# A change to a kernel

A Trainium2 kernel in Tile for eight cores. Each change is traced through the code before it is run; then its result is given, and at the end why.

## The inputs

From the reference program:

~~~python
kernel_name = 'mk_seq_postln_d1_jaxref_r4_96a1fb'
_drawn_inputs = setup_float32
def setup_float32(seed: int=0):
    np.random.seed(seed)
    _w = jnp.asarray
    def _L0_attn_setup():
        import jax, jax.numpy as jnp
        import numpy as np
        B, T, D, H = (4, 512, 256, 16)
        HD = D // H
        NEG = -np.finfo(np.float32).max
        key = jax.random.key(0)
        ks = jax.random.split(key, 9)
        s = 1.0 / np.sqrt(D)
        return {'x': jax.random.normal(ks[0], (B, T, D), jnp.float32), 'wq': jax.random.normal(ks[1], (D, D), jnp.float32) * s, 'bq': jax.random.normal(ks[2], (D,), jnp.float32) * 0.02, 'wk': jax.random.normal(ks[3], (D, D), jnp.float32) * s, 'bk': jax.random.normal(ks[4], (D,), jnp.float32) * 0.02, 'wv': jax.random.normal(ks[5], (D, D), jnp.float32) * s, 'bv': jax.random.normal(ks[6], (D,), jnp.float32) * 0.02, 'wo': jax.random.normal(ks[7], (D, D), jnp.float32) * s, 'bo': jax.random.normal(ks[8], (D,), jnp.float32) * 0.02}
    _L0_attn_in = _L0_attn_setup()
    def _L0_ffn_setup():
        import jax, jax.numpy as jnp
        import numpy as np
        D_MODEL = 256
        D_FF = 1024
        NUM_EXPERTS = 8
        B, N = (16, 256)
        key = jax.random.key(0)
        ks = jax.random.split(key, 7)
        s_in = 1.0 / np.sqrt(D_MODEL)
        s_ff = 1.0 / np.sqrt(D_FF)
        return {'x': jax.random.normal(ks[0], (B, N, D_MODEL), dtype=jnp.float32), 'Wr': jax.random.uniform(ks[1], (D_MODEL, NUM_EXPERTS), jnp.float32, -s_in, s_in), 'br': jax.random.uniform(ks[2], (NUM_EXPERTS,), jnp.float32, -s_in, s_in), 'W1': jax.random.uniform(ks[3], (NUM_EXPERTS, D_MODEL, D_FF), jnp.float32, -s_in, s_in), 'b1': jax.random.uniform(ks[4], (NUM_EXPERTS, D_FF), jnp.float32, -s_in, s_in), 'W2': jax.random.uniform(ks[5], (NUM_EXPERTS, D_FF, D_MODEL), jnp.float32, -s_ff, s_ff), 'b2': jax.random.uniform(ks[6], (NUM_EXPERTS, D_MODEL), jnp.float32, -s_ff, s_ff)}
    _L0_ffn_in = _L0_ffn_setup()
    _d = {'L0_attn_x': _L0_attn_in['x'], 'L0_attn_wq': _L0_attn_in['wq'], 'L0_attn_bq': _L0_attn_in['bq'], 'L0_attn_wk': _L0_attn_in['wk'], 'L0_attn_bk': _L0_attn_in['bk'], 'L0_attn_wv': _L0_attn_in['wv'], 'L0_attn_bv': _L0_attn_in['bv'], 'L0_attn_wo': _L0_attn_in['wo'], 'L0_attn_bo': _L0_attn_in['bo'], 'L0_ffn_Wr': _L0_ffn_in['Wr'], 'L0_ffn_br': _L0_ffn_in['br'], 'L0_ffn_W1': _L0_ffn_in['W1'], 'L0_ffn_b1': _L0_ffn_in['b1'], 'L0_ffn_W2': _L0_ffn_in['W2'], 'L0_ffn_b2': _L0_ffn_in['b2']}
    _x0 = _d['L0_attn_x']
    _d['L0_attn_x'] = jax.random.normal(jax.random.fold_in(jax.random.key(0), 1), (4, 1024, 256), dtype=_x0.dtype)
    del _x0
    return _d
def setup_float32(seed=0):
    import zlib
    import numpy as np
    out = dict(_drawn_inputs(seed))
    spreads = {}
    factors = {'L0_attn_bq': 8.0,
     'L0_attn_bk': 64.0,
     'L0_attn_bo': 2.962,
     'L0_ffn_b1': 4.001,
     'L0_ffn_b2': 3.171,
     'L0_attn_bv': 2.737}
    for name, (base, spread) in spreads.items():
        noise = np.random.default_rng([zlib.crc32(name.encode()), seed]).standard_normal(out[name].shape)
        drawn = base * np.exp(spread * noise) if base else spread * noise
        out[name] = jnp.asarray(drawn.astype(out[name].dtype))
    for name, factor in factors.items():
        out[name] = (out[name] * factor).astype(out[name].dtype)
    return out
def setup_inputs():
    return {k: jnp.asarray(v).astype(jnp.bfloat16) for k, v in setup_float32(0).items()}
~~~

## The kernel

This version passes the check below.

~~~python
import concourse.bass as bass
from concourse import mybir
from concourse.libnrt import get_dma_mask_from_physical, logical_to_physical_core_id, PhysicalAddress
from concourse.masks import make_identity
BF = mybir.dt.bfloat16
F32 = mybir.dt.float32
I32 = mybir.dt.int32
U32 = mybir.dt.uint32
ACT = mybir.ActivationFunctionType
ALU = mybir.AluOpType
ET = mybir.EngineType
EPS = 1e-5
GROUP = [list(range(8))]
def input_shard_spec():
    return {"L0_attn_x": (("core_a", "core_b"), None, None)}
def _route(arm, target):
    rp = logical_to_physical_core_id(target, arm.node_id_4)
    pa = PhysicalAddress.from_phys(rp, arm.node_id_4)
    return pa, get_dma_mask_from_physical(arm.pa.phys, rp)
def kernel(tc, ins, outs):
    nc = tc.nc
    out = outs[0]
    V, S, G, PE = nc.vector, nc.scalar, nc.gpsimd, nc.tensor
    x = ins["L0_attn_x"]
    with tc.sbuf_pool(name="sb", bufs=1) as sb, tc.sbuf_pool(name="wk", bufs=2) as wk, \
            tc.psum_pool(name="ps", bufs=1) as ps:
        xn = sb.tile([128, 8, 256], BF, name="xn")
        wq = sb.tile([128, 2, 256], BF, name="wq")
        wkk = sb.tile([128, 2, 256], BF, name="wkk")
        wv = sb.tile([128, 2, 256], BF, name="wv")
        wo = sb.tile([128, 2, 256], BF, name="wo")
        brow = sb.tile([6, 128], BF, name="brow")
        b1row = sb.tile([64, 128], BF, name="b1row")
        bo = sb.tile([1, 256], BF, name="bo")
        b2 = sb.tile([128, 8, 256], BF, name="b2")
        br = sb.tile([1, 8], BF, name="br")
        wr = sb.tile([128, 2, 8], BF, name="wr")
        xo = sb.tile([128, 4, 256], BF, name="xo")
        w1 = sb.tile([128, 8, 2, 1024], BF, name="w1")
        w2 = sb.tile([128, 8, 8, 256], BF, name="w2")
        xv = x[0].rearrange("(n p) d -> p n d", p=128)
        def wview(nm):
            return ins[nm].rearrange("(k p) f -> p k f", p=128)
        wz = sb.tile([128, 512], BF, name="wz")
        ident = sb.tile([128, 128], BF, name="ident")
        V.memset(ident[:], 0.0)
        V.memset(wz[:], 0.0)
        make_identity(nc, ident[:], nomemset=True)
        V.memset(b2[:], 0.0)
        nc.sync.dma_start(out=xn[:, 0:2], in_=xv[:, 0:2])
        S.dma_start(out=wq[:], in_=wview("L0_attn_wq"))
        nc.sync.dma_start(out=wkk[:], in_=wview("L0_attn_wk"))
        for i, nm in enumerate(("L0_attn_bq", "L0_attn_bk", "L0_attn_bv")):
            S.dma_start(out=brow[2 * i:2 * i + 2, :], in_=ins[nm].rearrange("(m p) -> m p", p=128))
        nc.sync.dma_start(out=xn[:, 2:4], in_=xv[:, 2:4])
        S.dma_start(out=wv[:], in_=wview("L0_attn_wv"))
        for t in range(2, 4):
            nc.sync.dma_start(out=xn[:, 2 * t:2 * t + 2], in_=xv[:, 2 * t:2 * t + 2])
        par_sp = nc.sync.partition_id() % 2
        nc.sync.dma_start(out=wo[:], in_=wview("L0_attn_wo"))
        nc.sync.dma_start(
            out=xo[:].rearrange("p n (o d) -> p n o d", o=1),
            in_=x[0].rearrange("(n p two) d -> p n two d", p=128, two=2)[:, :, bass.ds(par_sp, 1), :])
        nc.sync.dma_start(out=bo[:], in_=ins["L0_attn_bo"].rearrange("(o f) -> o f", o=1))
        nc.sync.dma_start(out=wr[:], in_=ins["L0_ffn_Wr"].rearrange("(k p) f -> p k f", p=128))
        nc.sync.dma_start(out=br[:], in_=ins["L0_ffn_br"].rearrange("(o f) -> o f", o=1))
        nc.sync.dma_start(out=b2[0:1], in_=ins["L0_ffn_b2"].rearrange("(o e) f -> o e f", o=1))
        nc.sync.dma_start(out=b1row[:], in_=ins["L0_ffn_b1"].rearrange("e (f p) -> (e f) p", p=128))
        for e in range(8):
            nc.sync.dma_start(out=w1[:, e], in_=ins["L0_ffn_W1"][e].rearrange("(k p) f -> p k f", p=128))
            nc.sync.dma_start(out=w2[:, e], in_=ins["L0_ffn_W2"][e].rearrange("(k p) f -> p k f", p=128))
        warm = sb.tile([1, 1], F32, name="warm")
        V.memset(warm[:], 0.0)
        S.activation(warm[:], warm[:], ACT.Exp)
        qmask = sb.tile([128, 2], F32, name="qmask")
        V.memset(qmask[:], 1.0)
        for a in range(4):
            G.affine_select(out=qmask[32 * a:32 * a + 32, 0:1], in_=qmask[32 * a:32 * a + 32, 0:1], pattern=[[0, 1]],
                            compare_op=ALU.is_ge, fill=0.0, base=15, channel_multiplier=-1)
            G.affine_select(out=qmask[32 * a:32 * a + 32, 1:2], in_=qmask[32 * a:32 * a + 32, 1:2], pattern=[[0, 1]],
                            compare_op=ALU.is_ge, fill=0.0, base=-16, channel_multiplier=1)
        m2 = sb.tile([128, 2, 64], BF, name="m2")
        V.memset(m2[:], 1.0)
        for c in range(2):
            G.affine_select(out=m2[0:64, c], in_=m2[0:64, c], pattern=[[1, 64]], compare_op=ALU.is_ge, fill=0.0,
                            base=0, channel_multiplier=-1)
            G.affine_select(out=m2[64:128, c], in_=m2[64:128, c], pattern=[[1, 64]], compare_op=ALU.is_ge, fill=0.0,
                            base=-(1 - c), channel_multiplier=-1)
        par_g = G.partition_id() % 2
        mask = sb.tile([128, 2, 64], BF, name="mask")
        for r in range(2):
            G.tensor_copy(mask[:, r:r + 1, :], m2[:, bass.ds(par_g, 1), :])
        ones = sb.tile([128, 1], BF, name="ones")
        V.memset(ones[:], 1.0)
        onesr = sb.tile([128, 128], BF, name="onesr")
        G.memset(onesr[:], 0.0)
        G.memset(onesr[0:1, :], 1.0)
        epst = sb.tile([128, 1], F32, name="epst")
        V.memset(epst[:], EPS)
        NP = 4
        pbuf = []
        for i in range(NP):
            pb = sb.tile([128, 2, 2, 1024], BF, name=f"pb{i}")
            V.memset(pb[:, :, :, 0:64], 0.0)
            pbuf.append(pb)
        va = []
        for t in range(4):
            v_ = sb.tile([128, 2, 16, 17], BF, name=f"va{t}")
            V.memset(v_[:, :, :, 16:17], 1.0)
            va.append(v_)
        rc = sb.tile([1, 8], F32, name="rc")
        V.memset(rc[:], 0.0)
        ev_t = [sb.tile([128, 8, 256], BF, name=f"every{t}") for t in range(4)]
        wrf = sb.tile([128, 2, 8], F32, name="wrf")
        brh = sb.tile([1, 8], F32, name="brh")
        def bank(k, dt=F32):
            n = 512 if dt == F32 else 1024
            return ps.tile([128, n], dt, name=f"bank{k}", tag=f"bank{k}{n}", bufs=1, offset=2048 * k)
        def mi(dt=F32):
            return bank(6, dt)
        def obank():
            return bank(7)
        scn = [0]
        def sct():
            k = scn[0] % 3
            scn[0] += 1
            return ps.tile([128, 2, 512], F32, name=f"sc{k}", tag=f"sc{k}", bufs=1, offset=4096 * k)
        wb = obank()
        for _ in range(5):
            PE.matmul(wb[:], lhsT=wz[:, 0:128], rhs=wz[:], start=True, stop=True)
        par_pe = PE.partition_id() % 2
        bcol = sb.tile([128, 6], F32, name="bcol")
        xT = [sb.tile([128, 2, 2, 2, 64], BF, name=f"xT{t}") for t in range(4)]
        kT = [sb.tile([128, 2, 256], BF, name=f"kT{t}") for t in range(4)]
        qT = [sb.tile([128, 2, 2, 128], BF, name=f"qT{t}") for t in range(4)]
        def ch_x(t, p, act=False):
            for kt in range(2):
                for b in range(2):
                    c = (kt * 2 + b) * 128
                    PE.transpose(p[:, c:c + 128], xn[:, 2 * t + b, kt * 128:kt * 128 + 128], ident[:])
            for kt in range(2):
                src = p[:, kt * 256:kt * 256 + 256].rearrange("p (b i two) -> p b two i", b=2, two=2)
                (S.copy if act else V.tensor_copy)(xT[t][:, kt], src)
        def ch_q(t, p, ms=(0, 1)):
            for m in ms:
                for kt in range(2):
                    PE.matmul(p[:, m * 128:m * 128 + 128], lhsT=wq[:, kt, m * 128:m * 128 + 128],
                              rhs=xT[t][:, kt, :, bass.ds(par_pe, 1), :].rearrange("p b o i -> p b (o i)"),
                              start=kt == 0, stop=kt == 1)
            for m in ms:
                V.scalar_tensor_tensor(
                    qT[t][:, m], p[:, m * 128:m * 128 + 128].unsqueeze(1).to_broadcast([128, 2, 128]), bcol[:, m:m + 1],
                    qmask[:].unsqueeze(2).to_broadcast([128, 2, 128]), op0=ALU.add, op1=ALU.mult)
        def ch_k(t, p, act=False, ms=(0, 1)):
            for m in ms:
                for kt in range(2):
                    PE.matmul(p[:, m * 256:m * 256 + 256], lhsT=wkk[:, kt, m * 128:m * 128 + 128],
                              rhs=xT[t][:, kt].rearrange("p b two i -> p (b two i)"), start=kt == 0, stop=kt == 1)
            if act:
                for m in ms:
                    S.activation(kT[t][:, m], p[:, m * 256:m * 256 + 256], ACT.Identity, bias=bcol[:, 2 + m:3 + m])
            else:
                V.tensor_tensor(kT[t][:], p[:, 0:512].rearrange("p (m k) -> p m k", m=2),
                                bcol[:, 2:4].unsqueeze(2).to_broadcast([128, 2, 256]), op=ALU.add)
        def ch_v(t, p):
            for b in range(2):
                for kt in range(2):
                    PE.matmul(p[:, b * 256:b * 256 + 256], lhsT=xT[t][:, kt, b].rearrange("p two i -> p (two i)"),
                              rhs=wv[:, kt], start=kt == 0, stop=kt == 1)
            V.tensor_copy(va[t][:, :, :, 0:16], p[:, 0:512].rearrange("p (b h d) -> p b h d", b=2, h=16))
        def s_piece(dst, t, u, g, s, k):
            m, rg = u // 2, 2 * (u % 2) + g
            rows = slice(32 * rg, 32 * rg + 32)
            q = qT[t][rows, m, s, 64:128] if k == 2 * t + 1 else qT[t][rows, m, s, 0:128]
            PE.matmul(dst, lhsT=kT[k // 2][rows, m, (k % 2) * 128:(k % 2) * 128 + 128], rhs=q, start=True, stop=True,
                      tile_position=(32 * rg, 0))
        def units(t):
            d = [2 * t + 1, 2 * t]
            rest = list(range(2 * t))
            if t == 0:
                return [[(0, d), (1, d)]]
            if t == 1:
                return [[(s, d + rest)] for s in range(2)]
            if t == 2:
                return [[(0, d), (1, d)], [(0, rest)], [(1, rest)]]
            return [[(0, d + rest[:2])], [(0, rest[2:])], [(1, d + rest[:2])], [(1, rest[2:])]]
        def poff(t, k):
            return 64 if k == 2 * t + 1 else 128 if k == 2 * t else 256 + 128 * k
        def unit(t, u, pb, un):
            sp = sct()
            col = 0
            segs = []
            for s, blks in un:
                c0 = col
                for k in blks:
                    w = 64 if k == 2 * t + 1 else 128
                    for g in range(2):
                        s_piece(sp[:, g, col:col + w], t, u, g, s, k)
                    col += w
                segs.append((s, col - c0, poff(t, blks[0])))
            s, w, o = segs[0]
            n = len(segs)
            if n == 2:
                S.activation(pb[:, :, :, o:o + w], sp[:, :, 0:2 * w].rearrange("p g (s w) -> p g s w", s=2),
                             ACT.Exp, scale=0.25)
            else:
                S.activation(pb[:, :, s, o:o + w], sp[:, :, 0:w], ACT.Exp, scale=0.25)
            if un[0][1][0] == 2 * t + 1:
                tgt = pb[:, :, s:s + n, 64:192]
                V.tensor_tensor(tgt, tgt, mask[:].rearrange("p a b -> p (a b)").unsqueeze(1).unsqueeze(1)
                                .to_broadcast([128, 2, n, 128]), op=ALU.mult)
        def pv(t, u, s, pb, o):
            for g in range(2):
                h = 8 * (u // 2) + 2 * (2 * (u % 2) + g) + s
                blks = [2 * t + 1, 2 * t] + list(range(2 * t))
                for i, k in enumerate(blks):
                    off = 0 if k == 2 * t + 1 else poff(t, k)
                    PE.matmul(o[:, h, :], lhsT=pb[:, g, s, off:off + 128], rhs=va[k // 2][:, k % 2, h, :],
                              start=i == 0, stop=i == len(blks) - 1)
        bop = sb.tile([128, 256], BF, name="bop")
        G.memset(bop[:], 0.0)
        bvb = sb.tile([128, 2], BF, name="bvb")
        x1 = [sb.tile([128, 256], BF, name=f"x1_{t}") for t in range(4)]
        x1T = sb.tile([128, 2, 512], BF, name="x1T")
        c012 = sb.tile([128, 2], F32, name="c012")
        c3 = sb.tile([128, 2], F32, name="c3")
        b1T = sb.tile([128, 64], F32, name="b1T")
        def rstd_dve(var):
            nv = wk.tile([128, 1], F32, name="nv")
            V.tensor_scalar(nv[:], var, scalar1=EPS, scalar2=-0.5, op0=ALU.add, op1=ALU.mult)
            ve = wk.tile([128, 1], F32, name="ve")
            V.tensor_scalar(ve[:], var, scalar1=EPS, scalar2=None, op0=ALU.add)
            y = wk.tile([128, 1], F32, name="y")
            V.tensor_scalar(y[:].bitcast(I32), ve[:].bitcast(I32), scalar1=-0.5, scalar2=float(0x5f3759df),
                            op0=ALU.mult, op1=ALU.add)
            a = wk.tile([128, 1], F32, name="a")
            for _ in range(3):
                V.scalar_tensor_tensor(a[:], y[:], nv[:], y[:], op0=ALU.mult, op1=ALU.mult)
                V.scalar_tensor_tensor(y[:], a[:], 1.5, y[:], op0=ALU.add, op1=ALU.mult)
            return y
        def rstd_act(var):
            sd = wk.tile([128, 1], F32, name="sd")
            S.activation(sd[:], var, ACT.Sqrt, bias=epst[:])
            y = wk.tile([128, 1], F32, name="yy")
            V.reciprocal(y[:], sd[:])
            return y
        def stats(y_ps):
            st = wk.tile([128, 6], F32, name="st")
            V.bn_stats(out=st[:], in_=y_ps)
            mv = wk.tile([128, 2], F32, name="mv")
            V.bn_aggr(out=mv[:], in_=st[:])
            return mv
        def scale_shift(dst, src, mv, r):
            V.tensor_scalar(dst, src, scalar1=mv[:, 0:1], scalar2=r[:], op0=ALU.subtract, op1=ALU.mult)
        def p_bo():
            p = mi()
            for kt in range(2):
                PE.matmul(p[0:1, 0:256], lhsT=bvb[:, kt:kt + 1], rhs=wo[:, kt], start=kt == 0, stop=False)
            PE.matmul(p[0:1, 0:256], lhsT=ones[0:1, :], rhs=bo[:], start=False, stop=True)
            V.tensor_copy(bop[0:1, :], p[0:1, 0:256])
        def p_b1():
            p = mi(BF)
            PE.transpose(p[:, 0:64], b1row[:], ident[0:64, 0:64])
            V.tensor_copy(b1T[:], p[:, 0:64])
        at_ = {}
        def p_norm(t, o):
            rec = wk.tile([128, 16], F32, name="rec")
            V.reciprocal(rec[:], o[:, :, 16])
            at = wk.tile([128, 16, 16], BF, name="at")
            V.tensor_tensor(at[:], o[:, :, 0:16], rec[:].unsqueeze(2).to_broadcast([128, 16, 16]), op=ALU.mult)
            at_[t] = at
        def p_at(t):
            p = mi(BF)
            at = at_[t]
            for kt in range(2):
                PE.transpose(p[:, kt * 128:kt * 128 + 128], at[:, 8 * kt:8 * kt + 8, :].rearrange("p h d -> p (h d)"),
                             ident[:])
            aT = wk.tile([128, 2, 128], BF, name="aT")
            V.tensor_copy(aT[:].rearrange("p a b -> p (a b)"), p[:, 0:256])
            at_[t] = aT
        def spin(k):
            w = bank(2)
            for _ in range(k):
                PE.matmul(w[:], lhsT=wz[:, 0:128], rhs=wz[:], start=True, stop=True)
        def p_y(t, last):
            y = mi()
            PE.matmul(y[:, 0:256], lhsT=ident[:], rhs=xo[:, t], start=True, stop=False)
            PE.matmul(y[:, 0:256], lhsT=onesr[:], rhs=bop[:], start=False, stop=False)
            for kt in range(2):
                PE.matmul(y[:, 0:256], lhsT=at_[t][:, kt], rhs=wo[:, kt], start=False, stop=kt == 1)
            if last:
                spin(4)
                mv = stats(y[:, 0:256])
                scale_shift(x1[t][:], y[:, 0:256], mv, rstd_act(mv[:, 1:2]))
            else:
                ys = wk.tile([128, 256], F32, name="ys")
                V.tensor_copy(ys[:], y[:, 0:256])
                mv = stats(ys[:])
                scale_shift(x1[t][:], ys[:], mv, rstd_dve(mv[:, 1:2]))
        def p_cx(t, last):
            p = mi()
            pb = p[:].bitcast(BF)
            for kt in range(2):
                PE.matmul(p[:, 256 + kt:257 + kt], lhsT=x1[t][:, kt * 128:kt * 128 + 128], rhs=ones[:], start=True, stop=True)
            if last:
                V.tensor_copy(c3[:], p[:, 256:258])
                p = bank(0, BF)
                pb = p[:]
            for kt in range(2):
                PE.transpose(pb[:, kt * 128:kt * 128 + 128], x1[t][:, kt * 128:kt * 128 + 128], ident[:])
            dst = x1T[:, :, t * 128:t * 128 + 128]
            src = pb[:, 0:256].rearrange("p (a b) -> p a b", a=2)
            if last:
                S.copy(dst, src)
                return
            V.tensor_copy(dst, src)
            if t == 0:
                V.tensor_copy(c012[:], p[:, 256:258])
            else:
                V.tensor_tensor(c012[:], c012[:], p[:, 256:258], op=ALU.add)
        def main(cc):
            cc.wait_entry_barrier(synchronizes=[rc[:]] + [e[:] for e in ev_t])
            with tc.manual_schedule(engines={ET.PE, ET.Activation}):
                attention()
            G.tensor_copy(wrf[:], wr[:])
            G.tensor_scalar(brh[:], br[:], scalar1=0.5, scalar2=None, op0=ALU.mult)
            router(cc)
        def attention():
            b0, b1, b2_, b3, b4, b5 = bank(0, BF), bank(1, BF), bank(2, BF), bank(3, BF), bank(4), bank(5)
            for kt, p in ((0, b0), (1, b1)):
                for b in range(2):
                    PE.transpose(p[:, b * 128:b * 128 + 128], xn[:, b, kt * 128:kt * 128 + 128], ident[:])
                src = p[:, 0:256].rearrange("p (b i two) -> p b two i", b=2, two=2)
                (S.copy if kt else V.tensor_copy)(xT[0][:, kt], src)
            PE.transpose(b2_[:, 0:6], brow[:], ident[0:6, 0:6])
            V.tensor_copy(bcol[:], b2_[:, 0:6])
            ch_x(1, b3, act=True)
            ch_q(0, b4, (0,))
            ch_k(0, b5, True, (0,))
            g6, g7 = mi(), obank()
            ch_q(0, g6, (1,))
            ch_k(0, g7, True, (1,))
            G.tensor_copy(bvb[:], bcol[:, 4:6])
            def extra(n):
                if n == 2:
                    ch_q(1, mi())
                    ch_k(1, obank())
                if n == 3:
                    ch_v(0, mi())
                    ch_v(1, obank())
            fill = {}
            def at(n, f):
                while n in fill:
                    n += 1
                fill[n] = f
            def chunk_at(t, steps):
                fs = (lambda: ch_x(t, mi(BF)), lambda: ch_q(t, mi()), lambda: ch_k(t, mi()), lambda: ch_v(t, mi()))
                for st, f in zip(steps, fs):
                    at(st, f)
            chunk_at(2, (5, 7, 8, 10))
            chunk_at(3, (13, 15, 17, 20))
            at(12, p_bo)
            at(36, p_b1)
            post_at = {0: (11, 14, 18), 1: (16, 19, 22), 2: (28, 30, 34)}
            for t, (a_, y_, c_) in post_at.items():
                at(a_, lambda t=t: p_at(t))
                at(y_, lambda t=t: p_y(t, False))
                at(c_, lambda t=t: p_cx(t, False))
            pvs = []
            n = q = 0
            for t in range(4):
                o = [None]
                for u in range(4):
                    pb = pbuf[q % NP]
                    q += 1
                    us = units(t)
                    for i, un in enumerate(us):
                        unit(t, u, pb, un)
                        extra(n)
                        done = {0: ((0, 1),), 1: ((0,), (1,)), 2: ((), (0,), (1,)), 3: ((), (0,), (), (1,))}[t][i]
                        for s in done:
                            pvs.append((n + 3, t, u, s, pb, o))
                        if n in fill:
                            fill.pop(n)()
                        while pvs and pvs[0][0] <= n:
                            run_pv(pvs.pop(0))
                        n += 1
            assert not fill, fill
            while pvs:
                run_pv(pvs.pop(0))
        def run_pv(item):
            _, t, u, s, pb, o = item
            if o[0] is None:
                o[0] = obank()
            ov = o[0][:, 0:272].rearrange("p (h d) -> p h d", h=16)
            pv(t, u, s, pb, ov)
            if u == 3 and s == 1:
                if t == 3:
                    sq = sb.tile([1, 1], F32, name="sq")
                    S.activation(sq[:], pb[0:1, 0, 1, 1023:1024], ACT.Sqrt)
                p_norm(t, ov)
                if t == 3:
                    spin(2)
                    p_at(3)
                    p_y(3, True)
                    p_cx(3, True)
        def router(cc):
            pr = bank(1)
            for i, c in enumerate((c012, c3)):
                for kt in range(2):
                    PE.matmul(pr[0:1, 0:8], lhsT=c[:, kt:kt + 1], rhs=wrf[:, kt], start=i + kt == 0, stop=i + kt == 2)
            sc = sb.tile([1, 8], F32, name="scr")
            V.scalar_tensor_tensor(sc[:], pr[0:1, 0:8], 1.0 / 1024.0, brh[:], op0=ALU.mult, op1=ALU.add)
            wp = bank(2)
            for _ in range(5):
                PE.matmul(wp[:], lhsT=ident[:], rhs=x1T[:, 0], start=True, stop=True)
            for arm in tc.SwitchCoreId([ET.Pool], n=128):
                pa, _ = _route(arm, arm.logical ^ 1)
                cc.remote_dma(rc[:], sc[:], remote_sem=cc.sems[4], pid=pa.pnc, routing_id=pa.rid, dma_engine_mask=0x1)
            cc.wait_inc(cc.sems[4], 1, acquire=[rc[:]])
            tot = sb.tile([1, 8], F32, name="tot")
            V.tensor_add(tot[:], sc[:], rc[:])
            mx = sb.tile([1, 8], F32, name="mx")
            ix = sb.tile([1, 8], U32, name="ix")
            V.max(mx[:], tot[:])
            V.max_index(ix[:], mx[:], tot[:])
            ev = nc.values_load(ix[0:1, 0:1], engines=[ET.PE, ET.Activation, ET.DVE], min_val=0, max_val=7,
                                skip_runtime_bounds_check_because="max_index over eight scores is in 0..7")
            with tc.manual_schedule(engines={ET.PE, ET.Activation, ET.DVE}):
                ffn(cc, ev)
        def ffn(cc, ev):
            b1v = b1T[:].rearrange("p (e f) -> p e f", e=8)
            hT = [sb.tile([128, 512], BF, name=f"hT{f}") for f in range(8)]
            for f in range(8):
                ph = bank(f % 4)
                for kt in range(2):
                    PE.matmul(ph[:], lhsT=w1[:, bass.ds(ev, 1), kt, f * 128:f * 128 + 128].rearrange("p o f -> p (o f)"),
                              rhs=x1T[:, kt], start=kt == 0, stop=kt == 1)
                if f % 2 == 0:
                    S.activation(hT[f][:], ph[:], ACT.Relu, bias=b1v[:, bass.ds(ev, 1), f])
                else:
                    V.tensor_scalar(hT[f][:], ph[:], scalar1=b1v[:, bass.ds(ev, 1), f], scalar2=0.0,
                                    op0=ALU.add, op1=ALU.max)
            ys = [bank(4 + t) for t in range(4)]
            pend = []
            def finish(t, yy, mv, sd):
                r = wk.tile([128, 1], F32, name="yy")
                V.reciprocal(r[:], sd[:])
                scale_shift(ev_t[t][:, 0], yy, mv, r)
            for t in range(4):
                yy = ys[t][:, 0:256]
                PE.matmul(yy, lhsT=ident[:], rhs=x1[t][:], start=True, stop=False)
                PE.matmul(yy, lhsT=onesr[:], rhs=b2[:, bass.ds(ev, 1), :].rearrange("p o f -> p (o f)"), start=False, stop=False)
            for t in range(4):
                yy = ys[t][:, 0:256]
                for f in range(8):
                    PE.matmul(yy, lhsT=hT[f][:, t * 128:t * 128 + 128],
                              rhs=w2[:, bass.ds(ev, 1), f, :].rearrange("p o f -> p (o f)"), start=False, stop=f == 7)
                mv = stats(yy)
                sd = wk.tile([128, 1], F32, name="sd")
                S.activation(sd[:], mv[:, 1:2], ACT.Sqrt, bias=epst[:])
                pend.append((t, yy, mv, sd))
                if t:
                    finish(*pend.pop(0))
            finish(*pend.pop(0))
            for arm in tc.SwitchCoreId([ET.Pool, ET.SP], n=128):
                me = arm.logical % 8
                root = arm.logical - me
                for t in range(4):
                    if me:
                        pa, mk = _route(arm, root)
                        cc.remote_dma(ev_t[t][:, me], ev_t[t][:, 0], remote_sem=cc.sems[t], pid=pa.pnc,
                                      routing_id=pa.rid, dma_engine_mask=mk)
                    else:
                        if t == 0:
                            cc.wait_entry_barrier(synchronizes=[])
                        tot_inc = 0
                        for r in range(1, 8):
                            rp = logical_to_physical_core_id(root + r, arm.node_id_4)
                            tot_inc += bin(get_dma_mask_from_physical(rp, arm.pa.phys)).count("1")
                        cc.wait_inc(cc.sems[t], tot_inc, acquire=[ev_t[t][:]])
                        nc.sync.dma_start(
                            out=out[:, 256 * t:256 * t + 256, :].rearrange("b (i two) d -> i b (two d)", two=2),
                            in_=ev_t[t][:].rearrange("p (b c) d -> p b (c d)", b=4))
        with tc.collective(replica_groups=GROUP, shared_outs=[rc[:]] + [e[:] for e in ev_t], sems=5) as cc:
            main(cc)
~~~

## The check

Each version is built for the chip and then run in the instruction-level simulator with its race detector on. The run must end, and the outputs must be finite and agree with the reference within bounds. A version can fail by a data race, a semaphore race, a deadlock, NaN or inf, wrong values, a read of memory that it has not written, or a refusal by the build. The simulator fills memory that was never written with NaN and refuses most reads of bytes that still belong to an earlier tile. Tile gives a tile its slot at its first write; tiles of one tag take their slots in the order in which the code first writes them, while other ready work may be reordered; a deadlock over slots is found when the kernel is built. The race detector takes semaphore waits and drains, with what follows from them, as order. Queue order serves between TensorE's matmuls and transposes, except in the row-tile case below; on another engine it does not order a compute instruction's write after an earlier compute instruction's read, whatever the distance. It also counts as data races, when nothing orders them, two engines on one PSUM bank and 32-partition quadrant, reads included; two matmuls from different row tiles of one tiling mode into one bank and quadrant; and two Pool instructions in which different Q7 cores both read or both write the same 16 partitions, the cores being counted from each operand's start partition. A wait on an engine's compute instruction covers its earlier compute instructions. Most reads of SBUF or PSUM bytes last written under another tensor's name are refused, padding included.

## Change 1, to the kernel above

~~~diff
--- before.py
+++ after.py
@@ -97,7 +97,7 @@
         G.memset(onesr[0:1, :], 1.0)
         epst = sb.tile([128, 1], F32, name="epst")
         V.memset(epst[:], EPS)
-        NP = 4
+        NP = 6
         pbuf = []
         for i in range(NP):
             pb = sb.tile([128, 2, 2, 1024], BF, name=f"pb{i}")
@@ -168,8 +168,7 @@
                     PE.matmul(p[:, b * 256:b * 256 + 256], lhsT=xT[t][:, kt, b].rearrange("p two i -> p (two i)"),
                               rhs=wv[:, kt], start=kt == 0, stop=kt == 1)
             V.tensor_copy(va[t][:, :, :, 0:16], p[:, 0:512].rearrange("p (b h d) -> p b h d", b=2, h=16))
-        def s_piece(dst, t, u, g, s, k):
-            m, rg = u // 2, 2 * (u % 2) + g
+        def s_piece(dst, t, m, rg, s, k):
             rows = slice(32 * rg, 32 * rg + 32)
             q = qT[t][rows, m, s, 64:128] if k == 2 * t + 1 else qT[t][rows, m, s, 0:128]
             PE.matmul(dst, lhsT=kT[k // 2][rows, m, (k % 2) * 128:(k % 2) * 128 + 128], rhs=q, start=True, stop=True,
@@ -186,37 +185,39 @@
             return [[(0, d + rest[:2])], [(0, rest[2:])], [(1, d + rest[:2])], [(1, rest[2:])]]
         def poff(t, k):
             return 64 if k == 2 * t + 1 else 128 if k == 2 * t else 256 + 128 * k
-        def unit(t, u, pb, un):
-            sp = sct()
+        def pair(t, m, pbs, un):
+            sps = [sct(), sct()]
             col = 0
             segs = []
             for s, blks in un:
                 c0 = col
                 for k in blks:
                     w = 64 if k == 2 * t + 1 else 128
-                    for g in range(2):
-                        s_piece(sp[:, g, col:col + w], t, u, g, s, k)
+                    for g in range(4):
+                        s_piece(sps[g // 2][:, g % 2, col:col + w], t, m, g, s, k)
                     col += w
                 segs.append((s, col - c0, poff(t, blks[0])))
             s, w, o = segs[0]
             n = len(segs)
-            if n == 2:
-                S.activation(pb[:, :, :, o:o + w], sp[:, :, 0:2 * w].rearrange("p g (s w) -> p g s w", s=2),
-                             ACT.Exp, scale=0.25)
-            else:
-                S.activation(pb[:, :, s, o:o + w], sp[:, :, 0:w], ACT.Exp, scale=0.25)
-            if un[0][1][0] == 2 * t + 1:
-                tgt = pb[:, :, s:s + n, 64:192]
-                V.tensor_tensor(tgt, tgt, mask[:].rearrange("p a b -> p (a b)").unsqueeze(1).unsqueeze(1)
-                                .to_broadcast([128, 2, n, 128]), op=ALU.mult)
-        def pv(t, u, s, pb, o):
-            for g in range(2):
-                h = 8 * (u // 2) + 2 * (2 * (u % 2) + g) + s
-                blks = [2 * t + 1, 2 * t] + list(range(2 * t))
-                for i, k in enumerate(blks):
-                    off = 0 if k == 2 * t + 1 else poff(t, k)
-                    PE.matmul(o[:, h, :], lhsT=pb[:, g, s, off:off + 128], rhs=va[k // 2][:, k % 2, h, :],
-                              start=i == 0, stop=i == len(blks) - 1)
+            for sp, pb in zip(sps, pbs):
+                if n == 2:
+                    S.activation(pb[:, :, :, o:o + w], sp[:, :, 0:2 * w].rearrange("p g (s w) -> p g s w", s=2),
+                                 ACT.Exp, scale=0.25)
+                else:
+                    S.activation(pb[:, :, s, o:o + w], sp[:, :, 0:w], ACT.Exp, scale=0.25)
+                if un[0][1][0] == 2 * t + 1:
+                    tgt = pb[:, :, s:s + n, 64:192]
+                    V.tensor_tensor(tgt, tgt, mask[:].rearrange("p a b -> p (a b)").unsqueeze(1).unsqueeze(1)
+                                    .to_broadcast([128, 2, n, 128]), op=ALU.mult)
+        def pv(t, m, un, pbs, o):
+            for i, pb in enumerate(pbs):
+                for g in range(2):
+                    for s, blks in un:
+                        h = 8 * m + 2 * (2 * i + g) + s
+                        for k in blks:
+                            off = 0 if k == 2 * t + 1 else poff(t, k)
+                            PE.matmul(o[:, h, :], lhsT=pb[:, g, s, off:off + 128], rhs=va[k // 2][:, k % 2, h, :],
+                                      start=k == 2 * t + 1, stop=k == (2 * t - 1 if t else 0))
         bop = sb.tile([128, 256], BF, name="bop")
         G.memset(bop[:], 0.0)
         bvb = sb.tile([128, 2], BF, name="bvb")
@@ -341,63 +342,53 @@
             ch_q(0, g6, (1,))
             ch_k(0, g7, True, (1,))
             G.tensor_copy(bvb[:], bcol[:, 4:6])
-            def extra(n):
-                if n == 2:
-                    ch_q(1, mi())
-                    ch_k(1, obank())
-                if n == 3:
-                    ch_v(0, mi())
-                    ch_v(1, obank())
-            fill = {}
-            def at(n, f):
-                while n in fill:
-                    n += 1
-                fill[n] = f
-            def chunk_at(t, steps):
-                fs = (lambda: ch_x(t, mi(BF)), lambda: ch_q(t, mi()), lambda: ch_k(t, mi()), lambda: ch_v(t, mi()))
-                for st, f in zip(steps, fs):
-                    at(st, f)
-            chunk_at(2, (5, 7, 8, 10))
-            chunk_at(3, (13, 15, 17, 20))
-            at(12, p_bo)
-            at(36, p_b1)
-            post_at = {0: (11, 14, 18), 1: (16, 19, 22), 2: (28, 30, 34)}
-            for t, (a_, y_, c_) in post_at.items():
-                at(a_, lambda t=t: p_at(t))
-                at(y_, lambda t=t: p_y(t, False))
-                at(c_, lambda t=t: p_cx(t, False))
-            pvs = []
-            n = q = 0
+            fill = {
+                1: [lambda: ch_q(1, mi()), lambda: ch_k(1, obank())],
+                2: [lambda: ch_v(0, mi()), lambda: ch_v(1, obank())],
+                3: [lambda: ch_x(2, mi(BF))],
+                4: [lambda: ch_q(2, mi()), lambda: ch_k(2, mi())],
+                5: [lambda: ch_v(2, mi())],
+                6: [p_bo, lambda: ch_x(3, mi(BF))],
+                7: [lambda: p_at(0), lambda: ch_q(3, mi())],
+                8: [lambda: p_y(0, False), lambda: ch_k(3, mi())],
+                9: [lambda: ch_v(3, mi())],
+                10: [lambda: p_at(1), lambda: p_cx(0, False)],
+                11: [lambda: p_y(1, False)],
+                13: [lambda: p_cx(1, False)],
+                14: [lambda: p_at(2)],
+                15: [lambda: p_y(2, False)],
+                17: [lambda: p_cx(2, False)],
+                18: [p_b1],
+            }
+            todo = []
+            n = 0
             for t in range(4):
                 o = [None]
-                for u in range(4):
-                    pb = pbuf[q % NP]
-                    q += 1
+                for m in range(2):
+                    pbs = [pbuf[(2 * (2 * t + m) + i) % NP] for i in range(2)]
                     us = units(t)
                     for i, un in enumerate(us):
-                        unit(t, u, pb, un)
-                        extra(n)
-                        done = {0: ((0, 1),), 1: ((0,), (1,)), 2: ((), (0,), (1,)), 3: ((), (0,), (), (1,))}[t][i]
-                        for s in done:
-                            pvs.append((n + 3, t, u, s, pb, o))
-                        if n in fill:
-                            fill.pop(n)()
-                        while pvs and pvs[0][0] <= n:
-                            run_pv(pvs.pop(0))
+                        pair(t, m, pbs, un)
+                        fs = fill.get(n, [])
+                        for f in fs[:1]:
+                            f()
+                        while todo and todo[0][0] <= n:
+                            run_pv(*todo.pop(0)[1:])
+                        for f in fs[1:]:
+                            f()
+                        todo.append((n + 2, t, m, un, pbs, o, m == 1 and i == len(us) - 1))
                         n += 1
-            assert not fill, fill
-            while pvs:
-                run_pv(pvs.pop(0))
-        def run_pv(item):
-            _, t, u, s, pb, o = item
+            for item in todo:
+                run_pv(*item[1:])
+        def run_pv(t, m, un, pbs, o, end):
             if o[0] is None:
                 o[0] = obank()
             ov = o[0][:, 0:272].rearrange("p (h d) -> p h d", h=16)
-            pv(t, u, s, pb, ov)
-            if u == 3 and s == 1:
+            pv(t, m, un, pbs, ov)
+            if end:
                 if t == 3:
                     sq = sb.tile([1, 1], F32, name="sq")
-                    S.activation(sq[:], pb[0:1, 0, 1, 1023:1024], ACT.Sqrt)
+                    S.activation(sq[:], pbs[1][0:1, 0, 1, 1023:1024], ACT.Sqrt)
                 p_norm(t, ov)
                 if t == 3:
                     spin(2)
~~~

### Trace

1. The diff, hunk by hunk.
 - `NP = 6`: two more SBUF buffers `pb4` and `pb5`, each [128, 2, 2, 1024] bf16, 8192 bytes per partition.
 - `s_piece` takes `m` and `rg` directly.
 - `unit` becomes `pair`: two `sct()` tiles at once, four row groups, two Exp activations, two mask multiplies.
 - `pv` runs per `un` rather than per finished (u, s). `start` and `stop` now depend on `k`, and all heads of t share one bank 7 tile.
 - The fill tables, `extra` and `pvs` are replaced by a `fill` dict, split as `fs[:1]` and `fs[1:]`, and `todo` with lag 2. Tags touched: `bank6512`, `bank61024`, `bank7512`.
 - `run_pv` takes `end`; the Sqrt preload reads `pbs[1]`.

2. Space. Per partition, in bytes, the large tiles are:
 - w1 32768 and w2 32768.
 - pb 6 × 8192 = 49152.
 - ev_t 4 × 4096 = 16384.
 - xn 4096, b2 4096, xo 2048.
 - the four attention weights at 1024 each, 4096.
 - va 4 × 1088 = 4352.
 - xT 4096, kT 4096, qT 4096.
 - hT 8192, x1 2048, x1T 2048, wz 1024.

 These sum to about 175360. The rest (identity, masks, bias rows, `wk` tiles) is some 10 KiB with padding. The Trainium skill gives about 208 KiB usable, that is 212992 bytes, so the buffers fit with more than 20 KiB to spare.

3. Row groups in `pair`. `for g in range(4)` writes `sps[g // 2][:, g % 2, col:col + w]` with `tile_position=(32 * rg, 0)`, rg = g. Could two row tiles meet in one bank? Each sct tile is [128, 2, 512] fp32, two banks. Row groups 0 and 1 use the two banks of the first tile; 2 and 3 use those of the second. Within one pair each bank sees one row group. Head mapping: old `rg = 2*(u%2)+g`, new tile index i stands for `u%2`, and `h = 8*m + 2*(2*i+g) + s` agrees.

4. Columns. The largest `un` at t=1 is d + rest = 64 + 128 × 3 = 448. At t=2, `[(0, d), (1, d)]` gives 2 × 192 = 384 and rest gives 512. At t=3, d + rest[:2] gives 448 and rest[2:] gives 512. All fit 512 columns. Three sc slots serve two tiles per pair, and each is read by its Exp in the same pair, so the slot chain always moves.

5. Reuse of `pbuf`. Index (2 × (2t+m) + i) % 6 gives pairs {0,1}, {2,3}, {4,5}, then {0,1} again at t=1, m=1. Steps: n=0 and 1 for t=0, n=2,3 and 4,5 for t=1, n=6,7,8 and 9,10,11 for t=2, n=12..15 and 16..19 for t=3. Buffers {0,1} from n=0 are read at n=2 and rewritten at n=4, and Tile orders that write after the read. The zero columns 0:64 are never overwritten. The Sqrt reads column 1023 of `pbs[1]`: at t=3, k=5 ends at 256 + 640 + 128 = 1024, and s=1 was written at n=19. The read is covered.

6. Producers before consumers. `ch_q(1)` and `ch_k(1)` run at n=1, before `pair` of t=1 at n=2. `ch_x(2)` is at 3, q and k at 4, v at 5, and t=2 starts at 6. `ch_x(3)` is at 6, q at 7, k at 8, v at 9, and t=3 starts at 12. `va[0]` comes from `ch_v(0, mi())` at n=2, in `fs[:1]`, before the first `run_pv` at n=2. `va[1]` comes in `fs[1:]` at n=2; t=1's first `run_pv` is at n=4.

7. Bank 7 at the first trips. `obank()` is tag `bank7512`, `bufs=1`, so one slot.
 - n=0: `pair`, no fill; todo gets (2, t=0, m=0, end False).
 - n=1: `ch_k(1, obank())` takes bank 7 and is drained by its V add; todo gets (3, t=0, m=1, end True).
 - n=2: `pair` of t=1, m=0; `fs[:1]` runs `ch_v(0, mi())`; then `while todo and todo[0][0] <= n` pops the m=0 item. Here `o[0] is None`, so `o[0] = obank()`, and `pv` writes heads 0 to 7 into it.
 - still n=2: `fs[1:]` runs `ch_v(1, obank())`, a second tile of the same tag, first written now.

8. Can that second tile get the slot? The slot belongs to t=0's `o[0]` until its last accessor. Its remaining accessors are the m=1 item, due at n=3, which writes heads 8 to 15 into the same `o[0]`, and `p_norm(0, ov)` after it. So `ch_v(1)`'s first matmul must wait for the n=3 `pv` matmuls on PE.

9. Could PE run those first? `pv` for m=1 reads `va[0]` and `pbuf` 2 and 3, both available, so data would permit it. But `attention()` runs inside `tc.manual_schedule(engines={ET.PE, ET.Activation})`, which keeps PE's instructions in written order. `ch_v(1)`'s matmuls are written at n=2, ahead of the n=3 `pv` matmuls. PE's next instruction waits for a slot whose release needs a later PE instruction. This is a cycle. No other slot exists: `bufs=1` with `offset=2048 * k`.

10. The removed order as a contrast: `extra(3)` called `ch_v(1, obank())` at n=3, and the first `run_pv` came after it in the same n. There bank 7 was free before `o` was opened. The new split puts the `while todo` loop between `ch_v(0)` and `ch_v(1)`, which reverses that.

11. Other bank 7 openings: t=1's tile opens at n=4, after `end` of t=0 at n=3; t=2's opens at n=8, after `end` of t=1 at n=7; t=3's opens at n=14, after `end` of t=2 at n=13. No later fill calls `obank()`. The cycle is only at n=2.

12. Accumulation in `pv`. At t=2, n=6 holds `[(0, d), (1, d)]`, so each of eight heads does `start=True` at k=5, then k=4 without. The Trainium skill's page on PSUM says a `first_mm` matmul clears the written bits of the whole 2 KiB bank on the quadrants written. The next head's start therefore clears the earlier head's bits. When `[(0, rest)]` arrives with `start=False`, k=0 finds its bit clear and overwrites, losing the diagonal part for all but the last-opened head. t=3 does the same between d + rest[:2] and rest[2:]. The reciprocal stays finite, because column 16 is overwritten with the same subset sum. This would be wrong values at run time. At t=0 and t=1 every `un` completes its heads, so those are sound.

13. Ranking. The slot cycle at n=2 follows from written PE order and one slot, and it is found when the kernel is built, before any value exists. The lost partial sums of step 12 would show only in a run. The forecast is a deadlock over bank 7, with wrong values second should the builder let PE reorder.

Verdict before the run: it deadlocks (chance of passing: 2 in 100).

### Result

The version deadlocked.

~~~text
concourse.bass_interp.DeadlockException: Deadlock detected!
Tile bank7_394 (needed by I-395, InstMatmult from kernel.py::168) is waiting for a slot of tag 'bank7512' of pool 'ps' (bufs=1); all of that tag's slots are held by bank7_377.
If the tiles on a line above must be live at the same time, raise bufs= for their tag or give some of them another tag.
If tiles on the same bytes must be live at the same time, give one of them other bytes, for example with offset= or a larger ring window.
Core 0, ins I-396, InstMatmult from kernel.py::168 deadlocked waiting for instruction I-395, InstMatmult from kernel.py::168 to start in instruction I-396
Core 0, ins I-397, InstMatmult from kernel.py::168 deadlocked waiting for instruction I-396, InstMatmult from kernel.py::168 to start in instruction I-397
Core 0, ins I-399, InstTensorCopy from kernel.py::170 deadlocked waiting for instruction I-396, InstMatmult from kernel.py::168 to complete in instruction I-399
Core 0, ins I-399, InstTensorCopy from kernel.py::170 deadlocked waiting for instruction I-398, InstMatmult from kernel.py::168 to complete in instruction I-399
Core 0, ins I-402, InstMatmult from kernel.py::174 deadlocked waiting for instruction I-398, InstMatmult from kernel.py::168 to start in instruction I-402
Core 0, ins I-403, InstMatmult from kernel.py::174 deadlocked waiting for instruction I-402, InstMatmult from kernel.py::174 to start in instruction I-403
Core 0, ins I-404, InstMatmult from kernel.py::174 deadlocked waiting for instruction I-403, InstMatmult from kernel.py::174 to start in instruction I-404
Core 0, ins I-405, InstMatmult from kernel.py::174 deadlocked waiting for instruction I-404, InstMatmult from concourse/kernel
~~~

## Trying a fix

Steps 7 to 9 found it: bank7_394 is the tile of ch_v(1), first written by I-395; bank7_377, holding tag 'bank7512' (bufs=1), is o[0] of t=0. Step 12's lost sums are mended too, by one zeroing start per o[0].

~~~diff
--- before.py
+++ after.py
@@ -218,5 +218,5 @@
                             off = 0 if k == 2 * t + 1 else poff(t, k)
                             PE.matmul(o[:, h, :], lhsT=pb[:, g, s, off:off + 128], rhs=va[k // 2][:, k % 2, h, :],
-                                      start=k == 2 * t + 1, stop=k == (2 * t - 1 if t else 0))
+                                      start=False, stop=k == (2 * t - 1 if t else 0))
         bop = sb.tile([128, 256], BF, name="bop")
         G.memset(bop[:], 0.0)
@@ -345,5 +345,5 @@
             fill = {
                 1: [lambda: ch_q(1, mi()), lambda: ch_k(1, obank())],
-                2: [lambda: ch_v(0, mi()), lambda: ch_v(1, obank())],
+                2: [lambda: ch_v(0, mi()), lambda: ch_v(1, mi())],
                 3: [lambda: ch_x(2, mi(BF))],
                 4: [lambda: ch_q(2, mi()), lambda: ch_k(2, mi())],
@@ -384,4 +384,5 @@
             if o[0] is None:
                 o[0] = obank()
+                PE.matmul(o[0][:, 0:272], lhsT=wz[:, 0:128], rhs=wz[:, 0:272], start=True, stop=False)
             ov = o[0][:, 0:272].rearrange("p (h d) -> p h d", h=16)
             pv(t, m, un, pbs, ov)
~~~

Bank 6 is freed by the copy of ch_v(0), which needs no later TensorE instruction, so the cycle is gone. One zero matmul per query tile writes all 272 columns and sets their bits; every head then adds, across pieces too. It adds four matmuls and no space. Pool, ring and fill orders recount cleanly. The remaining risk is a fault in the new schedule that the deadlock hid. Chance of passing: 88 in 100.

The patched version stopped with an error in the simulator.

~~~text
concourse.bass_interp.WorkerFailure: Worker process crashed during simulation: 1 (exit code 1), 2 (exit code 1), 3 (exit code 1), 4 (exit code 1), 5 (exit code 1), 6 (exit code 1), 7 (exit code 1), 8 (exit code 1)
Worker 1 raised RuntimeError: I-381: start=False matmul into bank7_377 outside an open accumulation group in that PSUM bank (none started, already stopped, or the data belongs to another group): missing start=True?
(The other workers' errors are in this exception's `raised`, and on stderr.)
~~~

### A second try, on top of the first

The slot cycle is gone, but the first try's single zeroing start fell short. Tile bank7_377 is o[0] of t=0, so by count I-378 is the zero matmul, and I-379 and I-380 are k=1 and k=0 of head 0, the latter with stop=True. I-381 is k=1 of head 1 with start=False, after that stop: of the three reasons in the message, "already stopped" fits. One stop ends the bank's group, while pv stops once per head. The original keeps each head's blocks consecutive, from start to stop, before the next head starts. The change split them at t=2 and t=3, which is step 12's fault. A repair must restore whole groups: queue a head only when its last block's Exp has been issued, then run all its blocks. The zero matmul is then needless.

~~~diff
--- before.py
+++ after.py
@@ -218,5 +218,5 @@
                             off = 0 if k == 2 * t + 1 else poff(t, k)
                             PE.matmul(o[:, h, :], lhsT=pb[:, g, s, off:off + 128], rhs=va[k // 2][:, k % 2, h, :],
-                                      start=False, stop=k == (2 * t - 1 if t else 0))
+                                      start=k == 2 * t + 1, stop=k == (2 * t - 1 if t else 0))
         bop = sb.tile([128, 256], BF, name="bop")
         G.memset(bop[:], 0.0)
@@ -377,5 +377,7 @@
                         for f in fs[1:]:
                             f()
-                        todo.append((n + 2, t, m, un, pbs, o, m == 1 and i == len(us) - 1))
+                        full = [(s, [2 * t + 1, 2 * t] + list(range(2 * t))) for s, blks in un
+                                if blks[-1] == (2 * t - 1 if t else 0)]
+                        todo.append((n + 2, t, m, full, pbs, o, m == 1 and i == len(us) - 1))
                         n += 1
             for item in todo:
@@ -384,5 +386,4 @@
             if o[0] is None:
                 o[0] = obank()
-                PE.matmul(o[0][:, 0:272], lhsT=wz[:, 0:128], rhs=wz[:, 0:272], start=True, stop=False)
             ov = o[0][:, 0:272].rearrange("p (h d) -> p h d", h=16)
             pv(t, m, un, pbs, ov)
~~~

Every head now runs start, its 2t + 2 blocks and stop without another group between, as in the passing kernel. Each s is queued once per t and m, and each end item still has heads. Buffers 2 and 3, last read at n=10, are rewritten at n=16; 4 and 5, read at n=5, at n=9. Bank 7 is opened at n=2, 4, 8 and 14, after the previous end. Only a hidden race or value fault is left to fear. Chance of passing: 91 in 100.

The patched version passed the check.

The pass confirms that the slot cycle is gone and that whole groups per head are accepted; it was not run on a chip. The patch cures both faults, though no run tested its hunks alone. At t=2 and t=3 it gives up issuing a head's finished pieces early. "A repair must restore whole groups" is too strong: by the message's rule, one start and one final stop per bank 7 tile would also give one group. "Bank 7 is opened at n=2, 4, 8 and 14" is not exact either: `obank()` is called at those steps, but the items due at n=8 and 14 now have no heads, so the tiles of t=2 and t=3 are first written, and take the slot, at n=9 and 15. That is still after the previous ends at n=7 and 13. Putting `ch_v(1, obank())` before the loop would also break the cycle.

## Why change 1 failed

The rule is in the code and the first message: `bufs=1` lets one `bank7512` tile live, and `tc.manual_schedule` fixes PE's order, so a holder's last access must not stand later on PE than the next tile's first write. Before the change, `ch_v(1, obank())` at n=3 came before the first `run_pv`, so its tile was drained before `o[0]` opened.

The second fault is the split accumulation at t=2 and t=3. By the Trainium skill's page on PSUM, a `first_mm` matmul clears the written bits of the whole bank on its quadrants, so a later matmul without it overwrites an earlier head's partial sum. The run of the first try adds the checker's own rule, here for `pv`'s matmuls: with `start=False` they need an open group in that bank, and a stop closes it. On the chip the stop flag has no observable effect, so the stop after each head would not by itself have spoiled the first try's sums. What protected these lines before was `pvs`, which queued a head only when all its blocks were done.

On a chip. The build stops while the instructions are being ordered, so no program exists and nothing reaches a chip.

The trace in hindsight. The forecast was right. Steps 7 to 9 decided it: the split at n=2, the slot held until n=3, and PE's fixed order.

The wrong values that step 12 foresees were never seen in a run: the first version stopped at the build, and the first try had other flags and was refused at t=0. They are what a chip would give; the simulator would likely have stopped with an error instead, which no run tested.

To carry over. When fills are moved around a loop that opens a long-lived tile of a `bufs=1` tag, list every allocation of that tag in the written order of the manually scheduled engine, and check that no access to the holder stands on that engine after the next tile's first write, and that none on another engine depends on an instruction that does. When a head's matmuls are split into pieces, check also which starts fall between them in the same bank and quadrants, and, for the checker, which stops.
